# A change to a kernel

A Trainium2 kernel in raw Bass. Each change is traced through the code before it is run; then its result is given, and at the end why.

## The inputs

The reference program's inputs, by name, type and shape:

~~~text
x: float32 [4, 1024, 512]
cond_1024: float32 [4, 512]
L1_cond_Wx: float32 [512, 2048]
L1_cond_Wh: float32 [512, 2048]
L1_cond_b: float32 [2048]
L2_cond_W_f: float32 [512, 512]
L2_cond_b_f: float32 [512]
L2_cond_W_i: float32 [512, 512]
L2_cond_b_i: float32 [512]
L2_cond_W_h: float32 [512, 512]
L2_cond_b_h: float32 [512]
L3_cond_Wx: float32 [512, 2048]
L3_cond_Wh: float32 [512, 2048]
L3_cond_b: float32 [2048]
~~~

## The kernel

This version passes the check below. Parts that the changes do not touch are left out, as marked.

~~~python
import concourse.bass as bass
from concourse import mybir
from contextlib import ExitStack
F32 = mybir.dt.float32
F16 = mybir.dt.float16
BF16 = mybir.dt.bfloat16
I32 = mybir.dt.int32
ALU = mybir.AluOpType
ACT = mybir.ActivationFunctionType
AX = mybir.AxisListType
B, T, D = 4, 1024, 512
P = 128
NC = D // P
Q = 32
NJ = P // Q
G4 = 4 * D
NG = 4 * NC
TB = T // P
U = 8
UB = U * B
ROUNDS = T // U
XCOLS = T * B
V = 4
VB = V * B
BETWEEN = 3
SUMS = NC * B
# ... lines 27 to 32 stand in the diff
H_SCALE = 2.0 ** 7
W_TOP = 2.0 ** 13
BIG = 3.0e38
class Sems:
    def __init__(self, nc, ctx, prefix, names):
        self.h = {n: ctx.enter_context(nc.semaphore(prefix + n)) for n in names.split()}
    def __getitem__(self, n):
        return self.h[n]
def in_chip_order():
    at = 0
    for chunk, gate, n in RUNS:
        yield at, slice(gate, gate + n), slice(chunk, chunk + NF)
        at += n * NF
def load_weight(dst, src, sp, sem, chunks=range(NC)):
    v = src.rearrange("(k p) (g m) -> p k g m", p=P, g=4)
    for k in chunks:
        for at, gates, units in in_chip_order():
# ... lines 50 to 59 stand in the diff
        w = [m.scratch[:, 2 * PART * D + i * T:2 * PART * D + (i + 1) * T] for i in range(8)]
        ax, pi, dd = w[0:4], w[4:6], w[6:8]
# ... lines 62 to 65 left out
        block = ctx.enter_context(nc.Block())
        def col(k, n):
            return sm[:, k * n_tiles + n:k * n_tiles + n + 1]
        def xt(n):
# ... lines 70 to 72 left out
        def _(sp):
            for k in range(B * TB // PART):
# ... lines 75 to 79 left out
                if k == 1:
                    with nc.allow_non_contiguous_dma(reason="small vectors, features to partitions"):
                        for c in range(NC):
# ... lines 83 to 89 stand in the diff
            pool.wait_ge(s["id0"], 1)
            nc.gpsimd.affine_select(out=m.ident[:], in_=m.ident[:], compare_op=ALU.not_equal, fill=1.0,
                                    base=0, pattern=[[-1, P]], channel_multiplier=1).then_inc(s["id0"], 1)
            nc.gpsimd.memset(m.eps[:], 1e-8)
            nc.gpsimd.memset(m.xa_all[:, NC * XCOLS:], 0.0).then_inc(s["one"], 1)
# ... lines 95 to 100 left out
                    nc.gpsimd.tensor_tensor(dd[n % 2], mk[:, n % 2, 0:T], mk[:, n % 2, 1:T + 1], ALU.subtract).then_inc(s["hot"], 1)
# ... lines 102 to 104 left out
                    nc.gpsimd.tensor_tensor(xt(n), xt(n), gm[:, n % 2, :], ALU.mult).then_inc(s["upd"], 1)
# ... lines 106 to 152 left out
        def _(dve):
# ... lines 154 to 157 left out
            def reciprocal(n):
                dve.wait_ge(s["absd"], n + 1)
                nc.vector.reciprocal(col(1, n), col(0, n)).then_inc(s["recl"], 1)
                dve.wait_ge(s["recl"], n + 1)
                nc.vector.tensor_scalar(col(2, n), col(1, n), 2.0, None, ALU.mult).then_inc(s["recs"], 1)
# ... lines 163 to 178 left out
                nc.vector.scalar_tensor_tensor(col(6, n), mk[:, n % 2, T:T + 1], BIG, col(5, n), ALU.mult, ALU.add).then_inc(s["gate2"], 1)
# ... lines 180 to 182 left out
                nc.vector.tensor_scalar(gm[:, n % 2, :], ax[n % 4], col(6, n), 1.0, ALU.is_ge, ALU.add).then_inc(s["msk"], 1)
            dve.wait_ge(s["cond"], 16 * NC)
            for i in range(n_tiles + 3):
                b, c = divmod(i, NC)
                if c == 0 and b < B:
                    for n in range(b * TB, (b + 1) * TB, 2):
                        dve.wait_ge(s["tp"], n + 1)
                        dst, src = out_of(n)
# ... lines 191 to 194 left out
                    cumulate(i - 2)
                if 1 <= i <= n_tiles:
# ... lines 197 to 207 stand in the diff
        M = NF * B
        H = sbt("H", [P, V, NC, Q], F16)
        HH = sbt("HH", [P, 2, V, NC * B])
        XC = sbt("XC", [P, NC, VB])
        SXB = sbt("SXB", [P, NC, VB])
        XH = sbt("XH", [P, 2, NC, Q], F16)
# ... lines 214 to 218 left out
        CS = sbt("CS", [P, NC, B])
        one_sig = sbt("one_sig", [P, 1])
        low, one_less, em = sbt("low", [P, 1]), sbt("one_less", [P, 1]), sbt("em", [P, 1])
        amaxk = sbt("amaxk", [P, 2 * NC])
        sums = sbt("sums", [P, SUMS])
        amax, amaxall = sbt("amax", [P, 2]), sbt("amaxall", [P, 2])
        usual_i = sbt("usual_i", [P, 1], I32)
        root, e2, rcp, rcpm, sc, sch, sx, common, inv, half_inv = (
            sbt(n, [P, 1]) for n in ("root", "e2", "rcp", "rcpm", "sc", "sch", "sx", "common", "inv", "half_inv"))
        class Half:
            def __init__(self, name, chunk):
                at = 0 if chunk == 0 else GA
                self.ks = range(chunk, chunk + NF)
                self.chunks = slice(chunk, chunk + NF)
                self.cols = slice(chunk * B, (chunk + NF) * B)
                self.banks = [pst(f"P{name}{i}") for i in range(2)]
                self.at, self.gif, self.o = at, (at, at + 3 * NF), (at + 3 * NF, at + 4 * NF)
                pre, state = pst("PRE" + name), sbt("GB" + name, [P, 6 * M])
                self.pre_gif, self.pre_o = (pre[:, 0:3 * M], None) if chunk == 0 else (pre[:, M:4 * M], None)
                self.pre = pre
                blocks = state[:].rearrange("p (n m) -> p n m", m=M)
# ... lines 240 to 248 stand in the diff
        wx_sb, stage, w16, wx16, junk = weights
        xt = x_all[:, 0:NC * XCOLS].rearrange("p (c n) -> p c n", c=NC)
        xt_ahead = x_all[:, 2 * VB:2 * VB + NC * XCOLS].rearrange("p (c n) -> p c n", c=NC)
        block = ctx.enter_context(nc.Block())
        tile_cols = lambda w, k, j, lo, hi: w[:, k, :].rearrange("p (gc j i) -> p gc j i", j=NJ, i=Q)[:, lo:hi, j, :]
# ... lines 254 to 265 stand in the diff
                v = b.rearrange("(g c j i) -> j g c i", g=4, j=NJ, i=Q)
                for at, gates, units in in_chip_order():
                    for g in range(gates.start, gates.stop):
                        here = (at + (g - gates.start) * NF) * Q
                        sp.dma_start(BF[:, here:here + NF * Q].rearrange("p (c i) -> p c i", c=NF),
                                     v[:, g, units, :]).then_inc(s["bias"], 16)
            sp.wait_ge(s["br0"], 1)
            for part in range(3):
# ... lines 274 to 284 stand in the diff
                by_step = lambda a: a.rearrange("p c (u b) -> p c u b", b=B)
                hi, lo = parts(XH[:, buf])[:, :, :, 0, :], parts(XH[:, buf])[:, :, :, 1, :]
                nc.gpsimd.tensor_tensor(XC[:], x, SXB[:], ALU.mult).then_inc(s["xscaled"], 1)
                nc.gpsimd.tensor_tensor(hi, by_step(x), by_step(SXB[:]), ALU.mult).then_inc(s["xhi"], 1)
                pool.wait_ge(s["xscaled"], n)
                pool.wait_ge(s["xhi"], n)
# ... lines 291 to 296 stand in the diff
            for k in range(NC):
                pool.wait_ge(s["amaxk"], k + 1)
                nc.gpsimd.tensor_scalar(g_cols(stage, k), g_cols(stage, k), 2.0, None, ALU.mult).then_inc(s["dbl"], 1)
            for k in range(NC):
                pool.wait_ge(s["amaxk"], NC + k + 1)
                nc.gpsimd.tensor_scalar(g_cols(wx_sb, k), g_cols(wx_sb, k), 2.0, None, ALU.mult).then_inc(s["dbl"], 1)
            pool.wait_ge(s["amax"], 2)
            nc.gpsimd.partition_all_reduce(amaxall[:], amax[:], P, bass.bass_isa.ReduceOp.max).then_inc(s["amaxall"], 1)
            pool.wait_ge(s["sxb"], 2)
            for n in range(2):
# ... lines 307 to 313 stand in the diff
                    pool.wait_ge(s["xh"], pool.snap(r * 2 + (v + 2)))
                    parts_of_x(xt_ahead[:, :, bass.ds(r * UB + v * VB, VB)], v, pool.snap(r * 2 + (v + 3)))
                    ready = pool.snap(r * U + (v * V + V + 1))
                    pool.wait_ge(s["h_a"], ready)
# ... lines 318 to 323 stand in the diff
            def bias_product(half, buf):
                for j in range(NJ):
                    nc.tensor.matmul(half.banks[buf][Q * j:Q * (j + 1), 0:GA * Q], ONES[:], BR[:, j, half_cols(half)],
                                     start=True, stop=False, skip_group_check=True)
            def x_product(half, buf, k, part):
                for j in range(NJ):
                    last = nc.tensor.matmul(half.banks[buf][Q * j:Q * (j + 1), 0:GA * Q], XH[:, buf, k, :],
                                            wx16[:, k, part, j, half_cols(half)], start=False, stop=False, skip_group_check=True)
                return last
            def h_product(half, buf, u, k, part):
                rows = 2 * B * (u + 1)
                for j in range(NJ):
                    last = nc.tensor.matmul(half.banks[buf][Q * j:Q * j + rows, 0:GA * Q], H[:, u, k, 0:rows],
                                            w16[:, part, k, j, half_cols(half)], start=False,
                                            stop=(k == NC - 1 and part == 1), skip_group_check=True)
                return last
            x_order = [(half, k, part) for half in (first, second) for k in range(NC) for part in range(2)]
# ... lines 341 to 346 stand in the diff
            bias_product(second, 0)
            wh_arrived(pe)
            pe.wait_ge(s["dbl"], NC)
            pe.wait_ge(s["cond"], 1)
            for k in range(NC):
                for half in (first, second):
                    for j in range(NJ):
                        last = nc.tensor.matmul(half.banks[0][Q * j:Q * j + B, 0:GA * Q], CS[:, k, :],
                                                tile_cols(stage, k, j, half.at, half.at + GA),
                                                start=False, stop=False, skip_group_check=True)
                last.then_inc(s["cond"], 1)
            pe.wait_ge(s["hi"], 2 * NC)
            pe.wait_ge(s["lo"], 2 * NC)
            pe.wait_ge(s["xh"], 1)
# ... lines 361 to 367 stand in the diff
                        pe.wait_ge(s["h_a"], now)
                        for k, part in of_first:
# ... lines 370 to 373 left out
                        for k, part in of_second:
                            last = h_product(first, v, u, k, part)
                        last.then_inc(s["gates_a"], 1)
                        for k, part in rest + of_second:
                            last = h_product(second, v, u, k, part)
                        last.then_inc(s["gates_b"], 1)
                        if u == 0:
                            pe.wait_ge(s["xh"], pe.snap(r * 2 + (v + 2)))
                            bias_product(first, 1 - v)
                            bias_product(second, 1 - v)
                        for half, k, part in x_order[4 * u:4 * u + 4]:
# ... lines 385 to 390 stand in the diff
                piece = slice(n * T, (n + 1) * T)
                if n >= 8:
                    act.wait_ge(s["sq"], n - 7)
                nc.scalar.activation(junk[:, n % 8, :], x_all[:, piece], ACT.Square, accum_out=sums[:, n:n + 1]).then_inc(s["sq"], 1)
# ... lines 395 to 399 left out
            for k in range(NC):
                act.wait_ge(s["dbl"], k + 1)
                for j in range(NJ):
                    last = nc.scalar.activation(w16[:, 0, k, j, :].rearrange("p (gc i) -> p gc i", i=Q),
                                                tile_cols(stage, k, j, 0, NG), ACT.Copy, scale=sch[:])
                last.then_inc(s["hi"], 1)
            for k in range(NC):
                act.wait_ge(s["dbl"], NC + k + 1)
                act.wait_ge(s["lo"], k + 1)
                act.wait_ge(s["cond"], k + 2)
                for j in range(NJ):
# ... lines 411 to 419 stand in the diff
                        nc.scalar.activation(first.tanhs, first.pre_gif.rearrange("p (n m) -> p n m", n=3), ACT.Tanh,
                                             scale=half_scale).then_inc(s["g_a"], 1)
                        act.wait_ge(s["pre_b"], now)
                        nc.scalar.activation(first.sig_o[:], first.pre_o, ACT.Sigmoid, scale=scale)
                        act.wait_ge(s["c_a"], now)
                        nc.scalar.activation(first.tanh_c, first.c, ACT.Tanh, scale=0.5).then_inc(s["tc_a"], 1)
                        nc.scalar.activation(second.tanhs, second.pre_gif.rearrange("p (n m) -> p n m", n=3), ACT.Tanh,
                                             scale=half_scale).then_inc(s["g_b"], 1)
                        act.wait_ge(s["preo_b"], now)
# ... lines 429 to 434 stand in the diff
                steps(1.0 / (W_TOP * H_SCALE), 0.5 / (W_TOP * H_SCALE))
            with act.Else():
                steps(inv[:], half_inv[:])
        @block.vector
        def _(dve):
# ... lines 440 to 445 left out
                nc.vector.tensor_reduce(amaxk[:, k:k + 1], stage[:, k, :], AX.X, ALU.max, apply_absolute_value=True).then_inc(s["amaxk"], 1)
            for k in range(NC):
                nc.vector.tensor_reduce(amaxk[:, NC + k:NC + k + 1], wx_sb[:, k, :], AX.X, ALU.max, apply_absolute_value=True).then_inc(s["amaxk"], 1)
            dve.wait_ge(s["amaxk"], 2 * NC)
            nc.vector.tensor_reduce(amax[:, 0:1], amaxk[:], AX.X, ALU.max, apply_absolute_value=True).then_inc(s["amax"], 1)
            dve.wait_ge(s["sq"], SUMS)
            nc.vector.tensor_reduce(amax[:, 1:2], sums[:], AX.X, ALU.max, apply_absolute_value=True).then_inc(s["amax"], 1)
            dve.wait_ge(s["bias"], 16 * 8)
            g_bias = BF[:].rearrange("p (h n) -> p h n", h=2)[:, :, 0:NF * Q]
            nc.vector.tensor_scalar(g_bias, g_bias, 2.0, None, ALU.mult).then_inc(s["biasd"], 1)
            dve.wait_ge(s["amaxall"], 1)
            nc.vector.tensor_scalar(e2[:].bitcast(I32), amaxall[:, 0:1].bitcast(I32), 0x7F800000, None, ALU.bitwise_and).then_inc(s["exponent"], 1)
            dve.wait_ge(s["exponent"], 1)
            nc.vector.tensor_scalar(e2[:], e2[:], 2.0 ** -80, 2.0 ** 80, ALU.max, ALU.min).then_inc(s["exponent"], 1)
            dve.wait_ge(s["exponent"], 2)
            nc.vector.tensor_scalar(low[:], e2[:], USUAL[0], None, ALU.is_ge).then_inc(s["exponent"], 1)
            dve.wait_ge(s["exponent"], 3)
            nc.vector.scalar_tensor_tensor(low[:], e2[:], USUAL[1], low[:], ALU.is_le, ALU.mult).then_inc(s["exponent"], 1)
            nc.vector.tensor_scalar(one_less[:], e2[:], -1.0, 1.0, ALU.mult, ALU.add).then_inc(s["exponent"], 1)
            dve.wait_ge(s["exponent"], 5)
            nc.vector.scalar_tensor_tensor(e2[:], one_less[:], low[:], e2[:], ALU.mult, ALU.add).then_inc(s["exponent"], 1)
            dve.wait_ge(s["root"], 1)
            nc.vector.tensor_scalar(em[:].bitcast(I32), root[:].bitcast(I32), 0x7F800000, None, ALU.bitwise_and).then_inc(s["exponent"], 1)
            dve.wait_ge(s["exponent"], 7)
            nc.vector.tensor_scalar(em[:], em[:], H_SCALE, 2.0 ** 40, ALU.max, ALU.min).then_inc(s["exponent"], 1)
            dve.wait_ge(s["exponent"], 8)
            nc.vector.scalar_tensor_tensor(low[:], em[:], H_SCALE, low[:], ALU.is_le, ALU.mult).then_inc(s["exponent"], 1)
# ... lines 473 to 475 left out
            nc.vector.tensor_copy(usual_i[:], low[:]).then_inc(s["usual"], 1)
            nc.vector.tensor_scalar(sc[:], rcp[:], W_TOP, None, ALU.mult).then_inc(s["prep"], 1)
            nc.vector.tensor_scalar(sx[:], rcpm[:], H_SCALE * H_SCALE, None, ALU.mult).then_inc(s["prep"], 1)
            nc.vector.tensor_scalar(sch[:], rcpm[:], rcp[:], W_TOP * H_SCALE, ALU.mult, ALU.mult).then_inc(s["prep"], 1)
            nc.vector.tensor_scalar(common[:], rcpm[:], rcp[:], W_TOP * H_SCALE * H_SCALE, ALU.mult, ALU.mult).then_inc(s["prep"], 1)
            nc.vector.tensor_scalar(inv[:], em[:], e2[:], 1.0 / (W_TOP * H_SCALE * H_SCALE), ALU.mult, ALU.mult).then_inc(s["prep"], 1)
            nc.vector.tensor_scalar(half_inv[:], em[:], e2[:], 0.5 / (W_TOP * H_SCALE * H_SCALE), ALU.mult, ALU.mult).then_inc(s["prep"], 1)
# ... lines 483 to 486 left out
            nc.vector.tensor_scalar(SXB[:], SXB[:], sx[:], None, ALU.mult).then_inc(s["sxb"], 1)
            dve.wait_ge(s["biasd"], 1)
            nc.vector.tensor_scalar(BF[:], BF[:], common[0:NJ, :], None, ALU.mult).then_inc(s["biasd"], 1)
            dve.wait_ge(s["biasd"], 2)
            nc.vector.tensor_copy(BP[:, 0, :], BF[:]).then_inc(s["biasd"], 1)
            dve.wait_ge(s["biasd"], 3)
            nc.vector.tensor_tensor(BF[:], BF[:], BP[:, 0, :], ALU.subtract).then_inc(s["biasd"], 1)
            dve.wait_ge(s["biasd"], 4)
            nc.vector.tensor_copy(BP[:, 1, :], BF[:]).then_inc(s["biasd"], 1)
            dve.wait_ge(s["biasd"], 5)
            nc.vector.tensor_tensor(BP[:, 2, :], BF[:], BP[:, 1, :], ALU.subtract).then_inc(s["biasd"], 1)
# ... lines 498 to 515 left out
            def both_parts(dst, u, cols):
                lo, hi = cols
# ... lines 518 to 528 left out
            def high_h(half, u):
                return nc.vector.scalar_tensor_tensor(next_h(half, u)[:, :, 0:B], by_unit(half.sig_o[:]), H_SCALE, by_unit(half.tanh_c),
                                                      ALU.mult, ALU.mult)
            def low_h(half, v, u):
# ... lines 533 to 544 stand in the diff
                        dve.wait_ge(s["tr_a"], now)
                        both_parts(first.pre_gif, u, first.gif).then_inc(s["pre_a"], 1)
                        dve.wait_ge(s["gates_b"], now)
                        transposed(second, v, second.gif).then_inc(s["tr_b"], 1)
# ... lines 549 to 564 left out
                        dve.wait_ge(s["pr_b"], now)
                        new_c(second).then_inc(s["c_b"], 1)
                        dve.wait_ge(s["tc_b"], now)
                        whole_h(second, v, u)
# ... lines 569 to 613 stand in the diff
        def _(pool):
            nc.gpsimd.memset(pad, 0.0)
            for q in range(NC * B):
                c, b = divmod(q, B)
                pool.wait_ge(s["sum"], q + 1)
# ... lines 619 to 696 stand in the diff
                nc.vector.tensor_tensor_scan(row(lr(c), b), running, ni, 0.0, ALU.mult, ALU.add).then_inc(s["hid"], 1)
                dve.wait_ge(s["hid"], q + 1)
# ... lines 699 to 705 stand in the diff
        tp = [ctx.enter_context(nc.psum_tensor(f"s_tp{i}", [P, 512], F32)) for i in range(8)]
        xo = m.xa_all[:, 0:B * TB * D].rearrange("p (n d) -> p n d", d=D)
        block = ctx.enter_context(nc.Block())
        @block.tensor
        def _(pe):
            for n in range(B * TB):
# ... lines 712 to 714 left out
                for c in range(NC):
                    src = m.xb[:, c, 0:XCOLS].rearrange("p (t b) -> p b t", b=B)[:, b, tb * P:(tb + 1) * P]
                    last = nc.tensor.transpose(tp[n % 8][:, c * P:(c + 1) * P], src, m.ident[:])
# ... lines 718 to 736 left out
class Memory:
    def __init__(self, nc, ctx):
        sbt = lambda n, shape: ctx.enter_context(nc.sbuf_tensor(n, shape, F32))
        self.xa_all = sbt("xa", [P, NC * XCOLS + XTAIL])
        self.xb_all = sbt("xb", [P, NC * XCOLS + XTAIL])
        self.scratch = sbt("scratch", [P, 14 * T])
        self.xa = self.xa_all[:, 0:NC * XCOLS].rearrange("p (c n) -> p c n", c=NC)
        self.xb = self.xb_all[:, 0:NC * XCOLS].rearrange("p (c n) -> p c n", c=NC)
        self.ident = sbt("ident", [P, P])
        self.cond = sbt("cond", [P, NC, B])
        self.bias2 = sbt("bias2", [P, 3, NC])
        self.eps = sbt("eps", [P, 1])
        self.one = sbt("one", [P, 1])
# ... lines 750 to 755 stand in the diff
        parts = self.scratch[:, 0:half].bitcast(F16).rearrange("p (s k j n) -> p s k j n", s=2, k=NC, j=NJ)
        x_parts = fp32[1].rearrange("p k n -> p (k n)").bitcast(F16).rearrange("p (k s j n) -> p k s j n", s=2, k=NC, j=NJ)
        return fp32 + [parts, x_parts, self.scratch[:, 0:8 * T].rearrange("p (n t) -> p n t", n=8)]
# ... lines 759 to 773 stand in the diff
        'L2_cond_b_i', 'L2_cond_W_h', 'L2_cond_b_h', 'L3_cond_Wx', 'L3_cond_Wh', 'L3_cond_b']
# ... lines 775 to 789 left out
~~~

## The check

Each version is built for the chip and then run in the instruction-level simulator with its race detector on. The run must end, and the outputs must be finite and agree with the reference within bounds. A version can fail by a data race, a semaphore race, a deadlock, NaN or inf, wrong values, a read of memory that it has not written, or a refusal by the build. The simulator fills memory that was never written with NaN and refuses most reads of bytes that still belong to an earlier tile. The race detector takes semaphore waits and drains, with what follows from them, as order. Queue order serves between TensorE's matmuls and transposes, except in the row-tile case below; on another engine it does not order a compute instruction's write after an earlier compute instruction's read, whatever the distance. It also counts as data races, when nothing orders them, two engines on one PSUM bank and 32-partition quadrant, reads included; two matmuls from different row tiles of one tiling mode into one bank and quadrant; and two Pool instructions in which different Q7 cores both read or both write the same 16 partitions, the cores being counted from each operand's start partition. A wait on an engine's compute instruction covers its earlier compute instructions. Most reads of SBUF or PSUM bytes last written under another tensor's name are refused, padding included.

## Change 1, to the kernel above

~~~diff
--- before.py
+++ after.py
@@ -27,6 +27,11 @@
 PREP = 6
 XTAIL = 2 * UB
 NF = NC // 2
+AHEAD = V
+AB = P
+LATE = T * B // AB - 1
+RPB = AB // UB
+EARLY = LATE - 2
 RUNS = ((0, 3, 1), (0, 0, 3), (NF, 3, 1), (NF, 0, 3))
 GA = NG // 2
 USUAL = (2.0 ** -6, 1.0)
@@ -50,10 +55,10 @@
             n = (gates.stop - gates.start) * NF
             sp.dma_start(dst[:, k, at * P:(at + n) * P].rearrange("p (g m) -> p g m", m=NF * P),
                          v[:, k, gates, units.start * P:units.stop * P]).then_inc(sem, 16)
-def load_and_sparsify(nc, m, x, cond, lstm_loads):
+def load_and_sparsify(nc, m, x, cond, lstm_loads, small):
     with ExitStack() as ctx:
         s = Sems(nc, ctx, "a_", "x0 x1 cond weights id0 tp cpv cps one absd recs recl expd thd zs cum le "
-                                "hot gat gate2 msk upd recp")
+                                "hot gat gate2 msk upd recp small")
         tp = [ctx.enter_context(nc.psum_tensor(f"tp{i}", [P, 512], F32)) for i in range(8)]
         PART = 4
         ring = m.scratch[:, 0:2 * PART * D].rearrange("p (n d) -> p n d", d=D)
@@ -83,7 +88,11 @@
                             sp.dma_start(m.cond[:, c, :], cond[:, c * P:(c + 1) * P].rearrange("b p -> p b")).then_inc(s["cond"], 16)
             for dst, src in lstm_loads:
                 load_weight(dst, src, sp, s["weights"])
+            with nc.allow_non_contiguous_dma(reason="small vectors, features to partitions"):
+                for dst, src in small:
+                    sp.dma_start(dst, src).then_inc(s["small"], 16)
             sp.wait_ge(s["weights"], 16 * len(RUNS) * NC * len(lstm_loads))
+            sp.wait_ge(s["small"], 16 * len(small))
         @block.gpsimd
         def _(pool):
             nc.gpsimd.memset(m.ident[:], 0.0).then_inc(s["id0"], 1)
@@ -197,11 +206,11 @@
                     reciprocal_pi(i - 1)
                 if i >= 3:
                     mask(i - 3)
-def lstm(nc, m, tag, x_all, weights, wh, b, wh_there, also_load=()):
+def lstm(nc, m, tag, x_all, weights, wh, b, wh_there, front=None):
     with ExitStack() as ctx:
         s = Sems(nc, ctx, tag, "bias biasd biasp exponent usual sxb xh xscaled xhi xw sq vmax root prep zero br0 ones amaxk amax amaxall cond dbl hi lo next "
                                "gates_a tr_a pre_a g_a pr_a c_a tc_a hi_a h_a "
-                               "gates_b tr_b to_b pre_b preo_b g_b pr_b c_b tc_b hi_b h_b xadd "
+                               "z fic fi1 gsum rec inorm ninfo stored tw cw gates_b tr_b to_b pre_b preo_b g_b pr_b c_b tc_b hi_b h_b xadd "
                                + " ".join(f"wh{k}" for k in range(wh_there, NC)))
         sbt = lambda n, shape, dt=F32: ctx.enter_context(nc.sbuf_tensor(tag + n, shape, dt))
         pst = lambda n: ctx.enter_context(nc.psum_tensor(tag + n, [P, 512], F32))
@@ -240,9 +249,15 @@
                 self.tanhs = state[:].rearrange("p (n two m) -> p n two m", two=2, m=M)[:, :, 0, :]
                 self.i_f, self.g_c, self.c = self.tanhs[:, 1:3, :], blocks[:, 0:2, :], blocks[:, 1, :]
                 self.products = sbt("PR" + name, [P, 2, M])[:]
-                self.tanh_c = pst("TC" + name)[:, 0:M]
+                self.tanh_c = tanhs_c[:, chunk * B:(chunk + NF) * B]
                 self.sig_o = sbt("SIGO" + name, [P, M])
+        tanhs_c = pst("TC")
         first, second = Half("A", 0), Half("B", NF)
+        if front:
+            Z = pst("Z")
+            FIC, GS, NORM = sbt("FIC", [P, 3, AB]), sbt("GS", [P, AB]), sbt("NORM", [P, 2, AB])
+            EPS = sbt("EPS", [P, AB])
+            turned = first.banks[1:] + second.banks[1:] + [first.pre, second.pre, tanhs_c, Z]
         assert first.o[1] == second.gif[0]
         first.pre_o, pre_o_and_gif, o_and_gif = second.pre[:, 0:M], second.pre[:, 0:4 * M], (first.o[0], second.gif[1])
         second.pre_o = first.pre[:, 3 * M:4 * M]
@@ -254,12 +269,25 @@
         by_unit = lambda a: a.rearrange("p (c b) -> p c b", b=B)
         g_cols = lambda w, k: w[:, k, :].rearrange("p (h n) -> p h n", h=2)[:, :, 0:NF * P]
         parts = lambda a: a.rearrange("p c (u s b) -> p c u s b", s=2, b=B)
+        def all_rounds(eng, a_round):
+            if not front:
+                with eng.Fori(0, ROUNDS) as r:
+                    a_round(r)
+                return
+            with eng.Fori(0, AHEAD) as r:
+                a_round(r)
+            with eng.Fori(1, ROUNDS // RPB) as block:
+                with eng.Fori(0, RPB) as c:
+                    a_round(eng.snap(block * RPB + c), c, block)
         def wh_arrived(eng, chunks=range(NC)):
             for k in chunks:
                 if k >= wh_there:
                     eng.wait_ge(s[f"wh{k}"], 16 * len(RUNS))
         @block.sync
         def _(sp):
+            if front:
+                for dst, src in front.loads:
+                    sp.dma_start(dst, src).then_inc(s["next"], 16)
             for k in range(wh_there, NC):
                 load_weight(stage, wh, sp, s[f"wh{k}"], [k])
             with nc.allow_non_contiguous_dma(reason="the bias in the order of the column tiles"):
@@ -274,11 +302,17 @@
                 sp.wait_ge(s["biasd"], 3 + 2 * part - (part == 2))
                 for j in range(NJ):
                     sp.dma_start(BR[part:part + 1, j, :], BP[j:j + 1, part, :]).then_inc(s["biasp"], 16)
-            for dst, src in also_load:
-                sp.dma_start(dst, src).then_inc(s["next"], 16)
             sp.wait_ge(s["biasp"], 16 * 3 * NJ)
-            if also_load:
-                sp.wait_ge(s["next"], 16 * len(also_load))
+            if front:
+                for n in range(AHEAD, ROUNDS):
+                    sp.wait_ge(s["ninfo"], n - AHEAD + 1)
+                    sp.dma_start(front.stored(n % RPB, n // RPB - 1), NORM[:]).then_inc(s["stored"], 16)
+                    if n == ROUNDS - 2:
+                        sp.wait_ge(s["stored"], 16 * (1 + RPB * EARLY))
+                        for c in range(NF):
+                            sp.dma_start(front.ratios(c, 0, EARLY), front.stored_ratios(c, 0, EARLY)).then_inc(s["next"], 16)
+                sp.wait_ge(s["stored"], 16 * (1 + ROUNDS - AHEAD))
+                sp.wait_ge(s["next"], 16 * (len(front.loads) + NF))
         @block.gpsimd
         def _(pool):
             def parts_of_x(x, buf, n):
@@ -291,6 +325,8 @@
                 nc.gpsimd.tensor_tensor(lo, by_step(XC[:]), hi, ALU.subtract).then_inc(s["xh"], 1)
             nc.gpsimd.memset(BR[:], 0.0).then_inc(s["br0"], 1)
             nc.gpsimd.memset(ONES[:], 0.0).then_inc(s["ones"], 1)
+            if front:
+                nc.gpsimd.memset(EPS[:], 1e-8).then_inc(s["stored"], 16)
             nc.gpsimd.memset(HH[:], 0.0).then_inc(s["xadd"], 2)
             pool.wait_ge(s["ones"], 1)
             nc.gpsimd.memset(ONES[0:3, :].rearrange("p (u s b) -> p u s b", s=2, b=B)[:, :, 0, :], 1.0).then_inc(s["ones"], 1)
@@ -307,7 +343,7 @@
                 if n:
                     pool.wait_ge(s["xh"], n)
                 parts_of_x(xt[:, :, n * VB:(n + 1) * VB], n, n + 1)
-            with pool.Fori(0, ROUNDS) as r:
+            def a_round(r, c=None, block=None):
                 for v in range(2):
                     done = pool.snap(r * 2 + (v + 1))
                     pool.wait_ge(s["xw"], done)
@@ -318,6 +354,19 @@
                     pool.wait_ge(s["h_b"], ready)
                     here = xt[:, :, bass.ds(r * UB + v * VB, VB)].rearrange("p c (u b) -> p c u b", b=B)
                     nc.gpsimd.tensor_tensor(here, here, HH[:, v].rearrange("p u (c b) -> p c u b", b=B), ALU.add).then_inc(s["xadd"], 1)
+                    if c is not None and v == 0:
+                        front_n = pool.snap(r - (AHEAD - 1))
+                        pool.wait_ge(s["fic"], front_n)
+                        nc.gpsimd.tensor_tensor(GS[:], FIC[:, 0], FIC[:, 1], ALU.add).then_inc(s["fi1"], 1)
+                        pool.wait_ge(s["fi1"], front_n)
+                        nc.gpsimd.tensor_tensor(GS[:], GS[:], EPS[:], ALU.add).then_inc(s["gsum"], 1)
+                        pool.wait_ge(s["rec"], front_n)
+                        nc.gpsimd.tensor_tensor(FIC[:, 1], FIC[:, 1], GS[:], ALU.mult).then_inc(s["inorm"], 1)
+                        pool.wait_ge(s["stored"], pool.snap(r * 16 - 16 * (AHEAD - 1)))
+                        nc.gpsimd.tensor_tensor(NORM[:, 0], FIC[:, 0], GS[:], ALU.mult)
+                        pool.wait_ge(s["inorm"], front_n)
+                        nc.gpsimd.tensor_tensor(NORM[:, 1], FIC[:, 2], FIC[:, 1], ALU.mult).then_inc(s["ninfo"], 1)
+            all_rounds(pool, a_round)
         @block.tensor
         def _(pe):
             half_cols = lambda half: slice(half.at * Q, (half.at + GA) * Q)
@@ -341,6 +390,18 @@
             of_first = [(k, part) for k in first.ks for part in range(2)]
             of_second = [(k, part) for k in second.ks for part in range(2)]
             in_between, rest = of_first[:BETWEEN], of_first[BETWEEN:]
+            def turn(n):
+                w, k = divmod(n, NC)
+                if n >= len(turned):
+                    pe.wait_ge(s["cw"], n - len(turned) + 1)
+                for h in range(NC):
+                    last = nc.tensor.transpose(turned[n % len(turned)][:, h * P:(h + 1) * P],
+                                               front.natural[:, w * NC + h, k * P:(k + 1) * P], m.ident[:])
+                last.then_inc(s["tw"], 1)
+            if front:
+                pe.wait_ge(s["next"], 16 * len(front.loads))
+                for n in range(len(turned)):
+                    turn(n)
             pe.wait_ge(s["biasp"], 16 * 3 * NJ)
             pe.wait_ge(s["ones"], 2)
             bias_product(first, 0)
@@ -361,7 +422,11 @@
             for half, k, part in x_order:
                 last = x_product(half, 0, k, part)
             last.then_inc(s["xw"], 1)
-            with pe.Fori(0, ROUNDS) as r:
+            if front:
+                for n in range(len(turned), 3 * NC):
+                    turn(n)
+                pe.wait_ge(s["cw"], 3 * NC)
+            def a_round(r, c=None, block=None):
                 for v in range(2):
                     for u in range(V):
                         now = pe.snap(r * U + (v * V + u + 1))
@@ -385,6 +450,15 @@
                             last = x_product(half, 1 - v, k, part)
                         if u == V - 1:
                             last.then_inc(s["xw"], 1)
+                        if c is not None and v == 0 and u > 0:
+                            if u == 1:
+                                pe.wait_ge(s["xadd"], pe.snap(r * 2 + 2))
+                            for k in range(NC):
+                                last = nc.tensor.matmul(Z[:, (u - 1) * AB:u * AB], front.wt[:, u - 1, k, bass.ds(c * P, P)],
+                                                        xt[:, k, bass.ds(block * AB - AB, AB)], start=(k == 0), stop=(k == NC - 1))
+                            if u == 3:
+                                last.then_inc(s["z"], 1)
+            all_rounds(pe, a_round)
         @block.scalar
         def _(act):
             for n in range(SUMS):
@@ -411,9 +485,14 @@
                     last = nc.scalar.activation(wx16[:, k, 0, j, :].rearrange("p (gc i) -> p gc i", i=Q),
                                                 tile_cols(wx_sb, k, j, 0, NG), ACT.Copy, scale=sc[:])
                 last.then_inc(s["hi"], 1)
+            if front:
+                for n in range(3 * NC):
+                    w, k = divmod(n, NC)
+                    act.wait_ge(s["tw"], NC * (w + 1))
+                    nc.scalar.activation(front.wt[:, w, k, :], turned[n % len(turned)][:], ACT.Copy).then_inc(s["cw"], 1)
             def steps(scale, half_scale):
                 nc.scalar.activation(one_sig[:], m.eps[:], ACT.Sigmoid)
-                with act.Fori(0, ROUNDS) as r:
+                def a_round(r, c=None, block=None):
                     for u in range(U):
                         now = act.snap(r * U + (u + 1))
                         act.wait_ge(s["pre_a"], now)
@@ -429,6 +508,12 @@
                         nc.scalar.activation(second.sig_o[:], second.pre_o, ACT.Sigmoid, scale=scale)
                         act.wait_ge(s["c_b"], now)
                         nc.scalar.activation(second.tanh_c, second.c, ACT.Tanh, scale=0.5).then_inc(s["tc_b"], 1)
+                        if c is not None and u == V - 1:
+                            act.wait_ge(s["z"], act.snap(r - (AHEAD - 1)))
+                            for w, f in enumerate((ACT.Sigmoid, ACT.Sigmoid, ACT.Identity)):
+                                last = nc.scalar.activation(FIC[:, w], Z[:, w * AB:(w + 1) * AB], f, bias=m.bias2[:, w, bass.ds(c, 1)])
+                            last.then_inc(s["fic"], 1)
+                all_rounds(act, a_round)
             act.wait_ge(s["usual"], 1)
             usual = act.value_load(usual_i[0:1, 0:1], min_val=0, max_val=1)
             with act.If(usual != 0):
@@ -533,12 +618,19 @@
                 nxt = next_h(half, u)
                 return nc.vector.scalar_tensor_tensor(nxt[:, :, B:2 * B], by_unit(HH[:, v, u, half.cols]), H_SCALE, nxt[:, :, 0:B],
                                                       ALU.mult, ALU.subtract)
-            with dve.Fori(0, ROUNDS) as r:
+            def a_round(r, c=None, block=None):
                 for v in range(2):
                     for u in range(V):
                         now = dve.snap(r * U + (v * V + u + 1))
                         if u == 0:
                             dve.wait_ge(s["xadd"], dve.snap(r * 2 + (v + 1)))
+                        if c is not None and v == 1 and u >= 2:
+                            if u == 2:
+                                dve.wait_ge(s["gsum"], dve.snap(r - (AHEAD - 1)))
+                            part = GS[:, (u - 2) * AB // 2:(u - 1) * AB // 2]
+                            last = nc.vector.reciprocal(part, part)
+                            if u == 3:
+                                last.then_inc(s["rec"], 1)
                         dve.wait_ge(s["gates_a"], now)
                         transposed(first, v, first.gif).then_inc(s["tr_a"], 1)
                         transposed(first, v, first.o)
@@ -569,45 +661,51 @@
                         high_h(second, u).then_inc(s["hi_b"], 1)
                         dve.wait_ge(s["hi_b"], now)
                         low_h(second, v, u).then_inc(s["h_b"], 1)
+            all_rounds(dve, a_round)
             dve.wait_ge(s["xadd"], 2 * ROUNDS + 2)
-def gated_scan(nc, m, biases2, pad, weights, wx, wh, ahead):
+class Front:
+    def __init__(self, nc, m, weights, biases):
+        self.m, self.natural, self.wt = m, m.natural_weights(), m.turned_weights()
+        self.kept = nc.dram_tensor("kept", (2, NC, P, T * B), F32, kind="Internal").ap()
+        units = lambda v: v.rearrange("(c p) -> p c", p=P)
+        self.loads = [(self.natural[:, w * NC:(w + 1) * NC, :], a.rearrange("(h p) d -> p h d", p=P)) for w, a in enumerate(weights)]
+        self.small = [(m.bias2[:, w, :], units(v)) for w, v in enumerate(biases)]
+    def stored(self, c, block):
+        return self.kept[:, c, :, block * AB:(block + 1) * AB].rearrange("w p n -> p w n")
+    def stored_ratios(self, c, lo, hi):
+        return self.kept[0, c, :, lo * AB:hi * AB]
+    def stored_infos(self, c):
+        return self.kept[1, c, :, 0:LATE * AB]
+    def ratios(self, c, lo, hi):
+        return self.m.xb[:, c, lo * AB:hi * AB]
+def gated_scan(nc, m, front, pad, weights, wx, wh, ahead):
     with ExitStack() as ctx:
-        s = Sems(nc, ctx, "g_", "next tw cw z f i gs rg fn inm ni ln one lc ex0 ex1 sn hid sum out small")
+        s = Sems(nc, ctx, "g_", "next z f cand gs rg fn inm ni tail ln one lc ex0 ex1 sn hid sum out "
+                                + " ".join(f"r{c} n{c}" for c in range(NC)))
         sbt = lambda n, shape, dt=F32: ctx.enter_context(nc.sbuf_tensor("g_" + n, shape, dt))
-        banks = [ctx.enter_context(nc.psum_tensor(f"g_z{i}", [P, 512], F32)) for i in range(8)]
-        TBB = P * B
-        natural = m.natural_weights()
-        wt = m.scratch[:, 0:3 * NC * D].rearrange("p (w k h) -> p w k h", w=3, k=NC)
-        F = sbt("F", [P, 2, TBB])
-        I = sbt("I", [P, 2, TBB])
-        GS = sbt("GS", [P, TBB])
+        banks = [ctx.enter_context(nc.psum_tensor(f"g_z{i}", [P, 512], F32)) for i in range(3)]
+        FIC, GS = sbt("FIC", [P, 3, NC, AB]), sbt("GS", [P, NC, AB])
         LC = sbt("LC", [P, 2, T + 1])
-        ni_buf = [m.scratch[:, 3 * NC * D + i * XCOLS:3 * NC * D + (i + 1) * XCOLS] for i in range(2)]
-        items = [(c, n) for c in range(NC) for n in range(TB)]
+        ni_buf = [m.scratch[:, i * XCOLS:(i + 1) * XCOLS] for i in range(2)]
         block = ctx.enter_context(nc.Block())
         row = lambda a, b: a.rearrange("p (t b) -> p b t", b=B)[:, b, :]
         lr = lambda c: m.xb[:, c, 0:XCOLS]
-        def blocks_and_scans(on_block, on_first, on_second):
-            for c, n in items:
-                if c < NC:
-                    on_block(c, n, c * TB + n)
-                if 0 < c < NC:
-                    (on_second if n % 2 else on_first)(c - 1, n // 2, (c - 1) * B + n // 2)
-            c = NC - 1
-            on_first(c, 0, c * B)
-            for b in range(B):
-                if b + 1 < B:
-                    on_first(c, b + 1, c * B + b + 1)
-                on_second(c, b, c * B + b)
+        last_cols = slice(LATE * AB, (LATE + 1) * AB)
         @block.sync
         def _(sp):
-            with nc.allow_non_contiguous_dma(reason="small vectors, features to partitions"):
-                for dst, src in biases2:
-                    sp.dma_start(dst, src).then_inc(s["small"], 16)
-            sp.wait_ge(s["small"], 16 * len(biases2))
-            sp.wait_ge(s["z"], 3 * NC * TB)
+            for c in range(NC):
+                done = EARLY if c < NF else 0
+                sp.dma_start(front.ratios(c, done, LATE), front.stored_ratios(c, done, LATE)).then_inc(s[f"r{c}"], 16)
+                if c < 2:
+                    sp.dma_start(ni_buf[c][:, 0:LATE * AB], front.stored_infos(c)).then_inc(s[f"n{c}"], 16)
+            for c in range(2, NC):
+                sp.wait_ge(s["sn"], (c - 1) * B)
+                sp.wait_ge(s["hid"], (c - 1) * B)
+                sp.dma_start(ni_buf[c % 2][:, 0:LATE * AB], front.stored_infos(c)).then_inc(s[f"n{c}"], 16)
+            sp.wait_ge(s["z"], 3)
+            sp.wait_ge(s["out"], NF * B)
+            load_weight(weights[0], wx, sp, s["next"])
             sp.wait_ge(s["out"], (NC - 1) * B)
-            load_weight(weights[0], wx, sp, s["next"])
             load_weight(weights[1], wh, sp, s["next"], range(ahead))
             sp.wait_ge(s["next"], 16 * len(RUNS) * (NC + ahead))
         @block.gpsimd
@@ -619,78 +717,65 @@
                 nc.gpsimd.tensor_tensor(row(lr(c), b), row(lr(c), b), row(m.xa[:, c, 0:XCOLS], b), ALU.add).then_inc(s["out"], 1)
         @block.tensor
         def _(pe):
-            for n in range(3 * NC):
-                w, k = divmod(n, NC)
-                if n >= 8:
-                    pe.wait_ge(s["cw"], n - 7)
-                for h in range(NC):
-                    last = nc.tensor.transpose(banks[n % 8][:, h * P:(h + 1) * P], natural[:, w * NC + h, k * P:(k + 1) * P], m.ident[:])
-                last.then_inc(s["tw"], 1)
-            pe.wait_ge(s["cw"], 3 * NC)
-            for n in range(NC * TB):
-                c, blk = divmod(n, TB)
-                if n >= 2:
-                    pe.wait_ge(s["f"], n - 1)
-                    pe.wait_ge(s["i"], n - 1)
-                    pe.wait_ge(s["ni"], n - 1)
-                for w in range(3):
+            for w in range(3):
+                for c in range(NC):
                     for k in range(NC):
-                        last = nc.tensor.matmul(banks[w * 2 + n % 2][:], wt[:, w, k, c * P:(c + 1) * P],
-                                                m.xa[:, k, blk * TBB:(blk + 1) * TBB], start=(k == 0), stop=(k == NC - 1))
-                    last.then_inc(s["z"], 1)
+                        last = nc.tensor.matmul(banks[w][:, c * AB:(c + 1) * AB], front.wt[:, w, k, c * P:(c + 1) * P],
+                                                m.xa[:, k, last_cols], start=(k == 0), stop=(k == NC - 1))
+                last.then_inc(s["z"], 1)
         @block.scalar
         def _(act):
-            act.wait_ge(s["small"], 16 * len(biases2))
-            def gates(c, blk, n):
-                act.wait_ge(s["z"], 3 * n + 1)
-                if n >= 2:
-                    act.wait_ge(s["ni"], n - 1)
-                nc.scalar.activation(F[:, n % 2], banks[n % 2][:], ACT.Sigmoid, bias=m.bias2[:, 0, c:c + 1]).then_inc(s["f"], 1)
-                act.wait_ge(s["z"], 3 * n + 2)
-                nc.scalar.activation(I[:, n % 2], banks[2 + n % 2][:], ACT.Sigmoid, bias=m.bias2[:, 1, c:c + 1]).then_inc(s["i"], 1)
-                act.wait_ge(s["fn"], n + 1)
-                nc.scalar.activation(lr(c)[:, blk * TBB:(blk + 1) * TBB], F[:, n % 2], ACT.Ln, bias=m.eps[:]).then_inc(s["ln"], 1)
+            for w, f in enumerate((ACT.Sigmoid, ACT.Sigmoid, ACT.Identity)):
+                act.wait_ge(s["z"], w + 1)
+                for c in range(NC):
+                    last = nc.scalar.activation(FIC[:, w, c], banks[w][:, c * AB:(c + 1) * AB], f, bias=m.bias2[:, w, c:c + 1])
+                last.then_inc(s["f" if w < 2 else "cand"], 1)
+            def logarithm(c):
+                if c == 0:
+                    act.wait_ge(s["fn"], 1)
+                act.wait_ge(s[f"r{c}"], 16)
+                nc.scalar.activation(lr(c), lr(c), ACT.Ln, bias=m.eps[:]).then_inc(s["ln"], 1)
             def exponentials(c, b, q):
                 act.wait_ge(s["lc"], q + 1)
                 lc = LC[:, q % 2]
                 nc.scalar.activation(row(lr(c), b), lc[:, 0:T], ACT.Exp, scale=-1.0, bias=lc[:, T:T + 1]).then_inc(s["ex0"], 1)
                 act.wait_ge(s["ex0"], q + 1)
                 nc.scalar.activation(lc[:, 1:T + 1], lc[:, 1:T + 1], ACT.Exp).then_inc(s["ex1"], 1)
-            blocks_and_scans(gates, exponentials, lambda c, b, q: None)
+            logarithm(0)
+            for c in range(NC):
+                if c + 1 < NC:
+                    logarithm(c + 1)
+                for b in range(B):
+                    exponentials(c, b, c * B + b)
         @block.vector
         def _(dve):
             nc.vector.memset(LC[:, :, 0:1], 0.0).then_inc(s["one"], 1)
-            for n in range(3 * NC):
-                w, k = divmod(n, NC)
-                dve.wait_ge(s["tw"], n + 1)
-                nc.vector.tensor_copy(wt[:, w, k, :], banks[n % 8][:]).then_inc(s["cw"], 1)
+            dve.wait_ge(s["f"], 2)
+            nc.vector.scalar_tensor_tensor(GS[:], FIC[:, 0], 1e-8, FIC[:, 1], ALU.add, ALU.add).then_inc(s["gs"], 1)
+            dve.wait_ge(s["gs"], 1)
+            nc.vector.reciprocal(GS[:], GS[:]).then_inc(s["rg"], 1)
+            dve.wait_ge(s["rg"], 1)
+            nc.vector.tensor_tensor(m.xb[:, :, last_cols], FIC[:, 0], GS[:], ALU.mult).then_inc(s["fn"], 1)
+            nc.vector.tensor_tensor(FIC[:, 1], FIC[:, 1], GS[:], ALU.mult).then_inc(s["inm"], 1)
+            dve.wait_ge(s["inm"], 1)
+            dve.wait_ge(s["cand"], 1)
+            nc.vector.tensor_tensor(FIC[:, 2], FIC[:, 2], FIC[:, 1], ALU.mult).then_inc(s["ni"], 1)
             dve.wait_ge(s["one"], 1)
-            dve.wait_ge(s["small"], 16 * len(biases2))
+            dve.wait_ge(s["ni"], 1)
             running = m.one[:].broadcast_to([P, T])
-            def ratios(c, blk, n):
-                f, i = F[:, n % 2], I[:, n % 2]
-                dve.wait_ge(s["f"], n + 1)
-                dve.wait_ge(s["i"], n + 1)
-                nc.vector.scalar_tensor_tensor(GS[:], f, 1e-8, i, ALU.add, ALU.add).then_inc(s["gs"], 1)
-                dve.wait_ge(s["gs"], n + 1)
-                nc.vector.reciprocal(GS[:], GS[:]).then_inc(s["rg"], 1)
-                dve.wait_ge(s["rg"], n + 1)
-                nc.vector.tensor_tensor(f, f, GS[:], ALU.mult).then_inc(s["fn"], 1)
-                nc.vector.tensor_tensor(i, i, GS[:], ALU.mult).then_inc(s["inm"], 1)
-                dve.wait_ge(s["inm"], n + 1)
-                dve.wait_ge(s["z"], 3 * n + 3)
-                if blk == 0 and c >= 2:
-                    dve.wait_ge(s["hid"], (c - 1) * B)
-                nc.vector.scalar_tensor_tensor(ni_buf[c % 2][:, blk * TBB:(blk + 1) * TBB], banks[4 + n % 2][:],
-                                               m.bias2[:, 2, c:c + 1], i, ALU.add, ALU.mult).then_inc(s["ni"], 1)
             def log_scan(c, b, q):
-                dve.wait_ge(s["ln"], (c + 1) * TB)
+                dve.wait_ge(s["ln"], c + 1)
                 if q >= 2:
                     dve.wait_ge(s["sum"], q - 1)
                 nc.vector.tensor_tensor_scan(LC[:, q % 2, 1:T + 1], running, row(lr(c), b), 0.0, ALU.mult, ALU.add).then_inc(s["lc"], 1)
             def hidden_scan(c, b, q):
                 ni = row(ni_buf[c % 2], b)
-                dve.wait_ge(s["ni"], (c + 1) * TB)
+                if b == 0:
+                    if c >= 2:
+                        dve.wait_ge(s["hid"], (c - 1) * B)
+                    nc.vector.tensor_copy(ni_buf[c % 2][:, last_cols], FIC[:, 2, c]).then_inc(s["tail"], 1)
+                    dve.wait_ge(s["tail"], c + 1)
+                    dve.wait_ge(s[f"n{c}"], 16)
                 dve.wait_ge(s["ex0"], q + 1)
                 nc.vector.tensor_tensor(ni, ni, row(lr(c), b), ALU.mult).then_inc(s["sn"], 1)
                 dve.wait_ge(s["sn"], q + 1)
@@ -699,7 +784,12 @@
                 dve.wait_ge(s["ex1"], q + 1)
                 nc.vector.scalar_tensor_tensor(row(lr(c), b), LC[:, q % 2, 1:T + 1], m.cond[:, c, b:b + 1], row(lr(c), b),
                                                ALU.mult, ALU.add).then_inc(s["sum"], 1)
-            blocks_and_scans(ratios, log_scan, hidden_scan)
+            items = [(c, b, c * B + b) for c in range(NC) for b in range(B)]
+            log_scan(*items[0])
+            for q, item in enumerate(items):
+                if q + 1 < len(items):
+                    log_scan(*items[q + 1])
+                hidden_scan(*item)
 def store(nc, m, out):
     with ExitStack() as ctx:
         s = Sems(nc, ctx, "s_", "tp cpv cps out")
@@ -750,6 +840,8 @@
         self.small = sbt("small", [P, 7 * B * NC])
     def natural_weights(self):
         return self.scratch[:, NC * G4:NC * G4 + 3 * NC * D].rearrange("p (n d) -> p n d", d=D)
+    def turned_weights(self):
+        return self.scratch[:, NC * G4:NC * G4 + 3 * NC * D].rearrange("p (w k h) -> p w k h", w=3, k=NC)
     def lstm_weights(self, region):
         half = NC * G4
         fp32 = [region[:, i * half:(i + 1) * half].rearrange("p (k n) -> p k n", k=NC) for i in range(2)]
@@ -759,15 +851,12 @@
 def program(nc, x, cond, wx1, wh1, b1, wf, bf, wi, bi, wh, bh, wx3, wh3, b3, out):
     with ExitStack() as ctx:
         m = Memory(nc, ctx)
-        units = lambda b: b.rearrange("(c p) -> p c", p=P)
         weights1, weights3 = m.lstm_weights(m.xb_all), m.lstm_weights(m.xa_all)
+        front = Front(nc, m, (wf, wi, wh), (bf, bi, bh))
         ahead = ((NC - 1) * XCOLS - NC * G4) // G4
-        natural = m.natural_weights()
-        load_and_sparsify(nc, m, x, cond, [(weights1[0], wx1), (weights1[1], wh1)])
-        lstm(nc, m, "p_", m.xa_all, weights1, wh1, b1, NC,
-             also_load=[(natural[:, w * NC:(w + 1) * NC, :], a.rearrange("(h p) d -> p h d", p=P)) for w, a in enumerate((wf, wi, wh))])
-        gated_scan(nc, m, [(m.bias2[:, w, :], units(b)) for w, b in enumerate((bf, bi, bh))], m.xb_all[:, NC * XCOLS:],
-                   weights3, wx3, wh3, ahead)
+        load_and_sparsify(nc, m, x, cond, [(weights1[0], wx1), (weights1[1], wh1)], front.small)
+        lstm(nc, m, "p_", m.xa_all, weights1, wh1, b1, NC, front)
+        gated_scan(nc, m, front, m.xb_all[:, NC * XCOLS:], weights3, wx3, wh3, ahead)
         lstm(nc, m, "q_", m.xb_all, weights3, wh3, b3, ahead)
         store(nc, m, out)
 _INS = ['x', 'cond_1024', 'L1_cond_Wx', 'L1_cond_Wh', 'L1_cond_b', 'L2_cond_W_f', 'L2_cond_b_f', 'L2_cond_W_i',
~~~

### Trace

1. Hunks in order.
 - Constants: AHEAD=4, AB=128, LATE=31, RPB=4, EARLY=29.
 - Load block: three bias DMAs into `m.bias2`, semaphore `small`.
 - `lstm`: new semaphores; the two tanh(c) banks become one, `tanhs_c`; new bank Z; FIC, GS, NORM, EPS; `turned` lists six banks.
 - `all_rounds`: 4 plain rounds, then blocks 1..31 by c 0..3.
 - Sync: weight loads first, stores to DRAM `kept`, early ratios into `m.xb`.
 - Pool, PE, ACT, DVE: a slice of the gate work per round.
 - `gated_scan`: most matmuls removed; loads, one last block of 128 columns, whole-chunk Ln, new scan order.
 - `turned_weights` views the bytes of `natural_weights`; `program` is rewired.

2. Loop arithmetic. `block * RPB + c` gives 4 for (1,0), 66 for (16,2), 127 for (31,3). `r - (AHEAD - 1)` gives 1, 63, 124. Every round 0..127 runs once. The sync loop runs n=4..127, 124 stores; `n // RPB - 1` runs 0..30 and equals PE's block-1 (`block * AB - AB`). These 31 blocks are columns 0..3967; gated_scan does 3968..4095. Counts agree.

3. PSUM: banks 2+2, PRE 2, TC 1, Z 1, eight in all. Could the shared TC bank collide, ACT writing `second.tanh_c` while DVE reads `first.tanh_c`? ACT waits `c_b`, set by `new_c(second)`. From `new_c(second)` to the end of the step the printed DVE code holds only second's work, so first's reads of tanh_c precede it on DVE, and a wait on `c_b` covers them. In the other direction, ACT writes `first.tanh_c` after the next step's `c_a`, which covers DVE's reads for second. Lines 549 to 564 are left out, but first's h cannot lie after them. No overlap remains.

4. Turning in place: `front.wt[:, w, k, :]` lies on natural's bytes for the same w. ACT waits `tw >= NC * (w + 1)`, so all four transposes of w are done: 4, 8, 12. PE's turn(6) waits cw≥1, turn(11) cw≥6. ACT after w=0 gives cw=4, which lets PE reach turn(9), tw=10; ACT then passes 8, gives cw=8, PE finishes at 12. Does PE arrive at turn(6) without needing ACT to have gone further? Its earlier waits `hi` and `xh` concern work that ACT issues before the copies, and `lo` concerns work that DVE issues behind its own waits on `hi`. No cycle. The `turned` banks omit banks[0], which hold bias and cond sums, and `pe.wait_ge(s["cw"], 3 * NC)` precedes the loop's use of the others.

5. Scratch ranges: natural is floats 8192..14335 of 14336; w16 and junk take 0..8191. They are disjoint. Loads are now issued at the block's start, and PE waits next≥48. The later two increments of `next` follow `ninfo`, which follows PE's loop, so no other increment can meet that wait.

6. Z in round r: PE at v=0, u=1 waits `xadd` ≥ 2r+2. The HH memset gave 2 and each half round gives 1, so all rounds below r are added: at r=4, value 10, columns 0..127 complete. Each 128-column group finishes before the next `start`, so clearing the bank's bits loses no open sum. Can PE overwrite Z of round r in r+1 before ACT has read it? It waits for Pool's xadd of round r, v=1; Pool issued that after waiting `fic` for round r. Ordered.

7. Possible cycle in the round: Pool, after its v=0 add, waits `fic`; ACT gives it after u=3 once PE's `z` comes. Pool then gives `gsum` and waits `rec`, which DVE gives at v=1, u=3. Does any engine need Pool's v=1 part before that? PE at v=1, u=0 wants xh 2r+3, from Pool's v=0 part; DVE wants xadd 2r+2, from round r-1. Neither does, so `rec` arrives. Round r+1 wants xh 2r+4, from Pool's v=1 part, which then runs.

8. Same-engine reuse. GS is rewritten by Pool in round r+1 after Pool reads it in r; queue order is not enough. The wait for the next `fic` chains through ACT, `z`, PE and Pool's v=1 xadd, which covers those reads. ACT's rewrite of FIC follows through the same `xadd`/`z` chain. The in-place product on FIC[:,1] follows `rec`, itself after `gsum`, covering the sum that read FIC[:,1]. DVE's halves are 0:64 and 64:128, the latter carrying `rec`. All closed.

9. `stored`: EPS contributes 16 from Pool. Pool at r=4 waits 16, at r=5 32, at r=127 1984 = 16·124. Store k+1 needs ninfo k+1, which comes only after store k completed, so one store is in flight at a time and partial counts cannot mix. NORM is not overwritten under a DMA. Sync at n=126 waits 16·117, covering blocks 0..28, exactly EARLY; the end waits 16·125.

10. Early ratios write `m.xb` chunks 0 and 1, floats 0..3711 and 4096..7807. These are wx_sb; live wx16 occupies 8192 upward. wx_sb's printed readers end before the loop. No conflict.

11. gated_scan loads: chunks 0,1 take columns 29·128..31·128, chunks 2,3 take all of 0..31·128. DVE writes `last_cols`; `logarithm` waits `fn` and its own `r{c}`. So every byte Ln reads has been written. ni_buf (0..8191) misses wt. The reload for c=2 waits sn≥4 and hid≥4, for c=3 both ≥8: the earlier user is finished. The tail copy waits `hid`, then `tail` and `n{c}` precede the product.

12. Scan order: log_scan(q+1) precedes hidden_scan(q); at q=3 it wants ln≥2, and ACT issues logarithm(1) before the c=0 exponentials. LC reuse waits `sum` q-1. Sync's waits for infos come after all four ratio loads. No cycle.

13. Removed waits: weights[0] overwrites xa chunks 0,1 after `z`≥3 and out≥8, that is all matmuls and both chunks' adds; weights[1] (chunks 2 of xa) after out≥12. The bias wait moved to the load block's `sp.wait_ge(s["small"], 16 * len(small))`.

14. Legality and space. Pool works on SBUF only; reciprocal and matmul operands are in allowed memories. `m.bias2[:, w, bass.ds(c, 1)]` as bias and `front.wt[..., bass.ds(c * P, P)]` as stationary operand sit at register offsets; the Trainium skill does not say that either is refused. New lstm tensors add 3584 bytes per partition; gated_scan shrinks from 18440 to 16392. Some lstm allocations are left out, so no exact total forms.

15. Weighing: no cycle, unordered access or wrong column was found. The riskiest new access is the shared tanh_c bank, closed by `act.wait_ge(s["c_b"], now)`; next is Z's reuse, closed by PE's xadd wait. The remaining doubt is the build's view of the register-offset operands and unseen space. The forecast is a pass.

Verdict before the run: it passes the check (chance of passing: 78 in 100).

### Result

The version was refused by the build.

~~~text
AssertionError: a register-held lhsT / LDWEIGHTS address is not supported with float32 operands
  line 370, in lstm: @block.tensor
  line 461, in _: all_rounds(pe, a_round)
  line 281, in all_rounds: a_round(eng.snap(block * RPB + c), c, block)
  line 457, in a_round: last = nc.tensor.matmul(Z[:, (u - 1) * AB:u * AB], front.wt[:, u - 1, k, bass.ds(c * P, P)],
~~~

## Why change 1 failed

Another version passed the same check. Against the failing version (the hunks that bear on the fault; 4 others are left out):

~~~diff
--- before.py
+++ after.py
@@ -208,10 +209,11 @@
                     mask(i - 3)
 def lstm(nc, m, tag, x_all, weights, wh, b, wh_there, front=None):
     with ExitStack() as ctx:
-        s = Sems(nc, ctx, tag, "bias biasd biasp exponent usual sxb xh xscaled xhi xw sq vmax root prep zero br0 ones amaxk amax amaxall cond dbl hi lo next "
+        s = Sems(nc, ctx, tag, "bias biasd biasp exponent usual sxb xh xscaled xhi xw sq root prep zero br0 ones amaxk amax amaxall cond dbl hi lo "
                                "gates_a tr_a pre_a g_a pr_a c_a tc_a hi_a h_a "
-                               "z fic fi1 gsum rec inorm ninfo stored tw cw gates_b tr_b to_b pre_b preo_b g_b pr_b c_b tc_b hi_b h_b xadd "
-                               + " ".join(f"wh{k}" for k in range(wh_there, NC)))
+                               "gates_b tr_b to_b pre_b preo_b g_b pr_b c_b tc_b hi_b h_b xadd "
+                               + " ".join(f"wh{k}" for k in range(wh_there, NC))
+                               + (" z chunk fic fi1 gsum rec inorm ninfo stored tw cw next" if front else ""))
         sbt = lambda n, shape, dt=F32: ctx.enter_context(nc.sbuf_tensor(tag + n, shape, dt))
         pst = lambda n: ctx.enter_context(nc.psum_tensor(tag + n, [P, 512], F32))
         M = NF * B
@@ -309,10 +311,10 @@
                     sp.dma_start(front.stored(n % RPB, n // RPB - 1), NORM[:]).then_inc(s["stored"], 16)
                     if n == ROUNDS - 2:
                         sp.wait_ge(s["stored"], 16 * (1 + RPB * EARLY))
-                        for c in range(NF):
+                        for c in range(1):
                             sp.dma_start(front.ratios(c, 0, EARLY), front.stored_ratios(c, 0, EARLY)).then_inc(s["next"], 16)
                 sp.wait_ge(s["stored"], 16 * (1 + ROUNDS - AHEAD))
-                sp.wait_ge(s["next"], 16 * (len(front.loads) + NF))
+                sp.wait_ge(s["next"], 16 * (len(front.loads) + 1))
         @block.gpsimd
         def _(pool):
             def parts_of_x(x, buf, n):
@@ -343,7 +345,11 @@
                 if n:
                     pool.wait_ge(s["xh"], n)
                 parts_of_x(xt[:, :, n * VB:(n + 1) * VB], n, n + 1)
+            if front:
+                pool.wait_ge(s["cw"], 3 * NC)
             def a_round(r, c=None, block=None):
+                if c is not None:
+                    nc.gpsimd.tensor_copy(front.chunk, front.wt_chunk(c)).then_inc(s["chunk"], 1)
                 for v in range(2):
                     done = pool.snap(r * 2 + (v + 1))
                     pool.wait_ge(s["xw"], done)
@@ -450,13 +456,15 @@
                             last = x_product(half, 1 - v, k, part)
                         if u == V - 1:
                             last.then_inc(s["xw"], 1)
-                        if c is not None and v == 0 and u > 0:
-                            if u == 1:
+                        if c is not None and (v, u) in GATES_AT:
+                            w = GATES_AT.index((v, u))
+                            if w == 0:
                                 pe.wait_ge(s["xadd"], pe.snap(r * 2 + 2))
+                                pe.wait_ge(s["chunk"], pe.snap(r - (AHEAD - 1)))
                             for k in range(NC):
-                                last = nc.tensor.matmul(Z[:, (u - 1) * AB:u * AB], front.wt[:, u - 1, k, bass.ds(c * P, P)],
+                                last = nc.tensor.matmul(Z[:, w * AB:(w + 1) * AB], front.chunk[:, w * NC + k, :],
                                                         xt[:, k, bass.ds(block * AB - AB, AB)], start=(k == 0), stop=(k == NC - 1))
-                            if u == 3:
+                            if w == 2:
                                 last.then_inc(s["z"], 1)
             all_rounds(pe, a_round)
         @block.scalar
@@ -666,10 +674,13 @@
 class Front:
     def __init__(self, nc, m, weights, biases):
         self.m, self.natural, self.wt = m, m.natural_weights(), m.turned_weights()
+        self.chunk = m.xb[:, 1, 0:3 * NC * P].rearrange("p (n h) -> p n h", h=P)
         self.kept = nc.dram_tensor("kept", (2, NC, P, T * B), F32, kind="Internal").ap()
         units = lambda v: v.rearrange("(c p) -> p c", p=P)
         self.loads = [(self.natural[:, w * NC:(w + 1) * NC, :], a.rearrange("(h p) d -> p h d", p=P)) for w, a in enumerate(weights)]
         self.small = [(m.bias2[:, w, :], units(v)) for w, v in enumerate(biases)]
+    def wt_chunk(self, c):
+        return self.wt.rearrange("p w k h -> p (w k) h")[:, :, bass.ds(c * P, P)]
     def stored(self, c, block):
         return self.kept[:, c, :, block * AB:(block + 1) * AB].rearrange("w p n -> p w n")
     def stored_ratios(self, c, lo, hi):
@@ -694,14 +705,14 @@
         @block.sync
         def _(sp):
             for c in range(NC):
-                done = EARLY if c < NF else 0
+                done = EARLY if c == 0 else 0
                 sp.dma_start(front.ratios(c, done, LATE), front.stored_ratios(c, done, LATE)).then_inc(s[f"r{c}"], 16)
                 if c < 2:
-                    sp.dma_start(ni_buf[c][:, 0:LATE * AB], front.stored_infos(c)).then_inc(s[f"n{c}"], 16)
+                    sp.dma_start(ni_buf[c][:, 0:LATE * AB], front.stored_infos(c)).then_inc(s[f"n{c % 2}"], 16)
             for c in range(2, NC):
                 sp.wait_ge(s["sn"], (c - 1) * B)
                 sp.wait_ge(s["hid"], (c - 1) * B)
-                sp.dma_start(ni_buf[c % 2][:, 0:LATE * AB], front.stored_infos(c)).then_inc(s[f"n{c}"], 16)
+                sp.dma_start(ni_buf[c % 2][:, 0:LATE * AB], front.stored_infos(c)).then_inc(s[f"n{c % 2}"], 16)
             sp.wait_ge(s["z"], 3)
             sp.wait_ge(s["out"], NF * B)
             load_weight(weights[0], wx, sp, s["next"])
~~~

The message names the call whose stationary operand is `front.wt[:, u - 1, k, bass.ds(c * P, P)]`. The call reaches PE through `a_round(eng.snap(block * RPB + c), c, block)`, where `c` comes from `eng.Fori(0, RPB)`. The offset `c * P` is therefore a register value, not a build-time number.

`Memory` allocates `scratch` through `sbt`, which fixes `F32`. `turned_weights` only slices and rearranges it, with no bitcast, so the operand is float32. Both conditions of the assertion hold, and the builder stops at the first such matmul. The rule comes from the message.

The kernel before the change used `wt[:, w, k, c * P:(c + 1) * P]` with a Python `c`, a fixed address.

The repair lets Pool copy the chosen slice, `nc.gpsimd.tensor_copy(front.chunk, front.wt_chunk(c))`. PE then loads `front.chunk[:, w * NC + k, :]`, where `w` and `k` are Python numbers, behind a wait on `chunk`. This cures the refusal. The moving operand keeps `bass.ds(block * AB - AB, AB)` and the version passes, so only the stationary side was at issue. `front.chunk` takes the first 1536 floats of chunk 1 of `m.xb`, which the early ratios of that chunk would have overwritten; hence `for c in range(1)` and `done = EARLY if c == 0 else 0`.

On a chip. The build refuses this version, so no program exists and nothing reaches a chip.

The trace in hindsight. Step 14 went wrong. It named the right operand, `front.wt[..., bass.ds(c * P, P)]` as stationary operand at a register offset, then closed it with "the Trainium skill does not say that either is refused". That was taken as permission, and the operand's dtype was not looked at.

The printed code shows what was special. Every printed stationary operand of the loop in the earlier version, such as `H[:, u, k, 0:rows]`, `XH[:, buf, k, :]` and `ONES[:]`, has a build-time address, and the removed gate matmul sliced with a Python `c`. The change was thus the first printed use of a register-held stationary address, and on float32 data. That should have ranked as the riskiest access. Step 15 instead put the shared tanh_c bank first and left the operand as a remaining doubt.

The other operand named in step 14, `m.bias2[:, w, bass.ds(c, 1)]`, is not touched by any printed hunk of the passing version. Step 4 also counts `xh` as work that ACT issues; the printed code has Pool raise it, in `parts_of_x`, and nothing printed there waits for the turned weights, so its finding of no cycle is not upset.

To carry over. When an unrolled loop becomes a register loop, check each matmul's stationary operand: a float32 one whose slice depends on the loop register is refused by this builder, while a register offset on the moving operand was accepted.
